# A change to a kernel

A Trainium2 kernel in Tile for eight cores. Each change is traced through the code before it is run; then its result is given, and at the end why.

## The inputs

From the reference program:

~~~python
kernel_name = 'mk_flamingo_gated_d1_seqx_r4_15021d'
~~~

The reference program's inputs, by name, type and shape, before any split over the cores:

~~~text
x: bfloat16 [4, 512, 512]
ctx_2048: bfloat16 [4, 512, 512]
g_xattn: bfloat16 [1]
g_ffn: bfloat16 [1]
L0_ffn_gamma: bfloat16 [512]
L0_ffn_beta: bfloat16 [512]
L0_ffn_mu: bfloat16 [512, 16, 128]
L0_ffn_scale: bfloat16 [1]
L0_ffn_W1: bfloat16 [16, 512, 128]
L0_ffn_b1: bfloat16 [16, 128]
L0_ffn_W2: bfloat16 [16, 128, 512]
L0_ffn_b2: bfloat16 [16, 512]
~~~

## The kernel

This version passes the check below.

~~~python
import concourse.tile as tile
from concourse import mybir
from concourse.libnrt import (
    PhysicalAddress,
    get_dma_mask_from_physical,
    logical_to_physical_core_id,
)
from concourse.masks import make_identity
BF = mybir.dt.bfloat16
F32 = mybir.dt.float32
ALU = mybir.AluOpType
ACT = mybir.ActivationFunctionType
AX = mybir.AxisListType
ENG = mybir.EngineType
MESH = ("core_a", "core_b")
EPS = 1e-5
MAGIC_FLOOR = 24576.0
def input_shard_spec():
    return {
        "x": (MESH, "hbm", None),
        "ctx_2048": (MESH, None, None),
        "L0_ffn_mu": (None, "hbm", None),
        "L0_ffn_W1": ("hbm", None, None),
        "L0_ffn_b1": ("hbm", None),
        "L0_ffn_W2": ("hbm", None, None),
        "L0_ffn_b2": ("hbm", None),
    }
def route(arm, rank):
    chip = arm.logical - arm.logical % 8
    phys = logical_to_physical_core_id(chip + rank, arm.node_id_4)
    pa = PhysicalAddress.from_phys(phys)
    mask = get_dma_mask_from_physical(arm.pa.phys, phys)
    return dict(pid=pa.pnc, routing_id=pa.rid, dma_engine_mask=mask)
def kernel(tc: tile.TileContext, ins: dict, outs: list) -> None:
    nc = tc.nc
    x_d, ctx_d = ins["x"], ins["ctx_2048"]
    mu_d = ins["L0_ffn_mu"]
    out = outs[0]
    V, S, G, T = nc.vector, nc.scalar, nc.gpsimd, nc.tensor
    with (
        tc.sbuf_pool(name="const", bufs=1) as cp,
        tc.sbuf_pool(name="wk", bufs=1) as wp,
        tc.psum_pool(name="ps", bufs=6) as pp,
        tc.psum_pool(name="pt", bufs=2) as ptp,
    ):
        e1s = cp.tile([128, 514], F32, name="e1s")
        e1r = cp.tile([128, 514], F32, name="e1r")
        snd = [cp.tile([128, 258], F32, name=f"snd{t}") for t in range(2)]
        rcv = [cp.tile([128, 258], F32, name=f"rcv{t}") for t in range(2)]
        yout = [cp.tile([128, 512], BF, name="yout0"), cp.tile([128, 256], BF, name="yout1"), cp.tile([128, 256], BF, name="yout2")]
        gat = [cp.tile([128, 8, 512], BF, name="gat0"), cp.tile([128, 8, 256], BF, name="gat1"), cp.tile([128, 8, 256], BF, name="gat2")]
        ctx_sb = wp.tile([128, 4, 512], BF, name="ctx_sb")
        x_sb = cp.tile([128, 2, 512], BF, name="x_sb")
        cv = ctx_d[0].rearrange("(nb p) k -> p nb k", p=128)
        nc.sync.dma_start(out=ctx_sb[:, 0:2], in_=cv[:, 0:2])
        nc.scalar.dma_start(out=x_sb[:], in_=x_d[0].rearrange("(p t) d -> p t d", t=2))
        nc.sync.dma_start(out=ctx_sb[:, 2:4], in_=cv[:, 2:4])
        sc3 = cp.tile([128, 3], BF, name="sc3")
        for i, k in enumerate(("g_xattn", "g_ffn", "L0_ffn_scale")):
            G.dma_start(out=sc3[:, i : i + 1], in_=ins[k][:].partition_broadcast(128))
        gam = cp.tile([128, 512], BF, name="gam")
        bet = cp.tile([128, 512], BF, name="bet")
        nc.sync.dma_start(out=gam[:], in_=ins["L0_ffn_gamma"][:].partition_broadcast(128))
        nc.sync.dma_start(out=bet[:], in_=ins["L0_ffn_beta"][:].partition_broadcast(128))
        b1r = wp.tile([8, 128], BF, name="b1r")
        nc.sync.dma_start(out=b1r[:], in_=ins["L0_ffn_b1"][:])
        mu = cp.tile([128, 4, 1024], BF, name="mu")
        nc.sync.dma_start(out=mu[:], in_=mu_d[:].rearrange("(c p) e s -> p c (e s)", p=128))
        W1 = cp.tile([128, 4, 8, 128], BF, name="W1")
        for c in range(4):
            nc.sync.dma_start(out=W1[:, c], in_=ins["L0_ffn_W1"][:, c * 128 : (c + 1) * 128].rearrange("e p h -> p e h"))
        W2 = cp.tile([128, 8, 512], BF, name="W2")
        nc.sync.dma_start(out=W2[:], in_=ins["L0_ffn_W2"][:].rearrange("e p d -> p e d"))
        b2b = cp.tile([128, 4, 512], BF, name="b2b")
        b2r = cp.tile([1, 4, 512], BF, name="b2r")
        b2v = ins["L0_ffn_b2"][:].rearrange("(e two) d -> two e d", two=2)
        nc.sync.dma_start(out=b2r[:], in_=b2v[1:2])
        nc.sync.dma_start(out=b2b[:], in_=b2v[0].partition_broadcast(128))
        ident = cp.tile([128, 128], BF, name="ident")
        make_identity(nc, ident[:])
        ones = cp.tile([128, 128], BF, name="ones")
        G.memset(ones[:], 1.0)
        identf = cp.tile([128, 128], F32, name="identf")
        G.tensor_copy(identf[:], ident[:])
        nhalf = cp.tile([128, 8], F32, name="nhalf")
        G.memset(nhalf[:], -0.5)
        XW = cp.tile([128, 4, 8, 132], BF, name="XW")
        G.memset(XW[:, :, :, 128:129], 1.0)
        def rsqrt(o, i):
            G.tensor_tensor(o, i, nhalf[:, 0 : i.shape[-1]], ALU.pow)
        th = cp.tile([128, 2], F32, name="th")
        S.activation(th[:], sc3[:, 0:2], ACT.Tanh)
        with tc.collective(
            replica_groups=[list(range(8))],
            shared_outs=[e1r[:], rcv[0][:], rcv[1][:], gat[0][:], gat[1][:], gat[2][:]],
            sems=6,
        ) as cc:
            amw = wp.tile([128, 16], BF, name="amw")
            for g in range(2):
                V.tensor_reduce(amw[:, g * 8 : g * 8 + 8], ctx_sb[:, 2 * g : 2 * g + 2].rearrange("p a (b k) -> p (a b) k", k=128), AX.X, ALU.max, apply_absolute_value=True)
            pa = ptp.tile([16, 128], BF, name="pa", tag="pt")
            T.transpose(pa[:], amw[:], ident[:])
            amc = wp.tile([16, 1], BF, name="amc")
            V.tensor_reduce(amc[:], pa[:], AX.X, ALU.max)
            pb = pp.tile([128, 16], F32, name="pb", tag="ps")
            T.matmul(pb[:], amc[:].to_broadcast([16, 128]), ident[0:16, 0:16], start=True, stop=True)
            st = wp.tile([128, 2, 6], F32, name="st")
            mv = wp.tile([128, 2, 2], F32, name="mv")
            for t in range(2):
                V.bn_stats(st[:, t], x_sb[:, t])
                V.bn_aggr(mv[:, t], st[:, t])
            rs = wp.tile([128, 2], F32, name="rs")
            V.tensor_scalar(rs[:], mv[:, :, 1], EPS, None, ALU.add)
            rsqrt(rs[:], rs[:])
            safw = wp.tile([128, 16], F32, name="safw")
            V.tensor_scalar(safw[:], pb[:], 1e-6, None, ALU.max)
            scw = wp.tile([128, 16], F32, name="scw")
            V.reciprocal(scw[:], safw[:])
            V.tensor_scalar(scw[:], scw[:], 448.0, None, ALU.mult)
            dqw = wp.tile([128, 16], F32, name="dqw")
            V.tensor_scalar(dqw[:], safw[:], th[:, 0:1], 1.0 / 448.0, ALU.mult, ALU.mult)
            qw = wp.tile([128, 4, 512], F32, name="qw")
            pw = wp.tile([128, 4, 512], F32, name="pw")
            rw = wp.tile([128, 4, 512], BF, name="rw")
            def quant_w(nb):
                for kb in range(4):
                    i = nb * 4 + kb
                    S.activation(qw[:, nb, kb * 128 : (kb + 1) * 128], ctx_sb[:, nb, kb * 128 : (kb + 1) * 128], ACT.Copy, scale=scw[:, i : i + 1])
                S.activation(pw[:, nb], qw[:, nb], ACT.Abs, scale=1048576.0)
                V.tensor_scalar(pw[:, nb], pw[:, nb], MAGIC_FLOOR, None, ALU.max)
                V.tensor_tensor(qw[:, nb], pw[:, nb], qw[:, nb], ALU.add)
                G.tensor_tensor(rw[:, nb], pw[:, nb], qw[:, nb], ALU.subtract)
            xc = wp.tile([128, 2, 512], F32, name="xc")
            for t in range(2):
                V.tensor_scalar(xc[:, t], x_sb[:, t], mv[:, t, 0:1], None, ALU.subtract)
            quant_w(0)
            am = wp.tile([128, 8], F32, name="am")
            V.tensor_reduce(am[:], xc[:].rearrange("p a (b k) -> p (a b) k", k=128), AX.X, ALU.max, apply_absolute_value=True)
            saf = wp.tile([128, 8], F32, name="saf")
            scx = wp.tile([128, 8], F32, name="scx")
            dqx = wp.tile([128, 8], F32, name="dqx")
            for t in range(2):
                V.tensor_scalar(saf[:, t * 4 : t * 4 + 4], am[:, t * 4 : t * 4 + 4], rs[:, t : t + 1], 1e-4, ALU.mult, ALU.max)
            V.reciprocal(scx[:], saf[:])
            for t in range(2):
                V.tensor_scalar(scx[:, t * 4 : t * 4 + 4], scx[:, t * 4 : t * 4 + 4], rs[:, t : t + 1], 448.0, ALU.mult, ALU.mult)
            V.tensor_scalar(dqx[:], saf[:], 1.0 / 448.0, None, ALU.mult)
            quant_w(1)
            qx = wp.tile([128, 8, 128], F32, name="qx")
            px = wp.tile([128, 8, 128], F32, name="px")
            wx = wp.tile([128, 8, 128], F32, name="wx")
            rx = wp.tile([128, 8, 128], BF, name="rx")
            xT = wp.tile([128, 4, 256], BF, name="xT")
            xcb = xc[:].rearrange("p a (b k) -> p (a b) k", k=128)
            def quant_x(t):
                sl = slice(t * 4, t * 4 + 4)
                V.tensor_tensor(qx[:, sl], xcb[:, sl], scx[:, sl].unsqueeze(2).to_broadcast([128, 4, 128]), ALU.mult)
                S.activation(px[:, sl], qx[:, sl], ACT.Abs, scale=1048576.0)
                V.scalar_tensor_tensor(wx[:, sl], px[:, sl], MAGIC_FLOOR, qx[:, sl], ALU.max, ALU.add)
                V.scalar_tensor_tensor(rx[:, sl], px[:, sl], MAGIC_FLOOR, wx[:, sl], ALU.max, ALU.subtract)
                for i in range(t * 4, t * 4 + 4):
                    V.tensor_scalar(rx[:, i], rx[:, i], dqx[:, i : i + 1], None, ALU.mult)
                pt = ptp.tile([128, 4, 128], BF, name="ptx", tag="pt")
                for kb in range(4):
                    T.transpose(pt[:, kb], rx[:, t * 4 + kb], ident[:])
                S.activation(xT[:, :, t * 128 : (t + 1) * 128], pt[:], ACT.Copy)
            quant_w(2)
            quant_x(0)
            quant_w(3)
            wT = wp.tile([128, 4, 512], BF, name="wT")
            for kb in range(4):
                pt = ptp.tile([128, 512], BF, name="ptw", tag="pt")
                for nb in range(4):
                    T.transpose(pt[:, nb * 128 : (nb + 1) * 128], rw[:, nb, kb * 128 : (kb + 1) * 128], ident[:])
                V.tensor_tensor(
                    wT[:, kb].rearrange("p (a b) -> p a b", b=128),
                    pt[:].rearrange("p (a b) -> p a b", b=128),
                    dqw[:].rearrange("p (a b) -> p b a", b=4)[:, kb].unsqueeze(2).to_broadcast([128, 4, 128]),
                    ALU.mult,
                )
            x1 = cp.tile([128, 2, 512], F32, name="x1")
            st2 = wp.tile([128, 2, 6], F32, name="st2")
            mv2 = wp.tile([128, 2, 2], F32, name="mv2")
            r2 = wp.tile([128, 2], F32, name="r2")
            ssq = wp.tile([128, 2], F32, name="ssq")
            rn = cp.tile([128, 2], F32, name="rn")
            junk = wp.tile([128, 512], BF, name="junk")
            xg = wp.tile([128, 2, 512], F32, name="xg")
            xl = cp.tile([128, 2, 512], BF, name="xl")
            e1v = e1s[:, 0:512].bitcast(BF).rearrange("p (c n) -> p c n", c=4)
            def tile_ln(t):
                pm = pp.tile([128, 512], F32, name="pm", tag="ps")
                T.matmul(pm[:], ident[:], x_sb[:, t], start=True, stop=False)
                for kb in range(4):
                    T.matmul(pm[:], xT[:, kb, t * 128 : (t + 1) * 128], wT[:, kb], start=False, stop=kb == 3)
                V.bn_stats(st2[:, t], pm[:])
                V.bn_aggr(mv2[:, t], st2[:, t])
                V.tensor_scalar(r2[:, t : t + 1], mv2[:, t, 1:2], 1.0 + EPS, EPS * EPS, ALU.mult, ALU.add)
                rsqrt(r2[:, t : t + 1], r2[:, t : t + 1])
                V.scalar_tensor_tensor(xg[:, t], pm[:], mv2[:, t, 0:1], gam[:], ALU.subtract, ALU.mult)
                S.activation(x1[:, t], pm[:], ACT.Copy)
                V.scalar_tensor_tensor(xl[:, t], xg[:, t], r2[:, t : t + 1], bet[:], ALU.mult, ALU.add)
                S.activation(junk[:], xl[:, t], ACT.Square, accum_out=ssq[:, t : t + 1])
                V.tensor_scalar(rn[:, t : t + 1], ssq[:, t : t + 1], 1e-24, None, ALU.max)
                rsqrt(rn[:, t : t + 1], rn[:, t : t + 1])
                V.tensor_scalar(rn[:, t : t + 1], rn[:, t : t + 1], sc3[:, 2:3], None, ALU.mult)
                pt = ptp.tile([128, 4, 128], BF, name="ptn", tag="pt")
                for c in range(4):
                    T.transpose(pt[:, c], xl[:, t, c * 128 : (c + 1) * 128], ident[:])
                S.activation(e1v[:, :, t * 128 : (t + 1) * 128], pt[:], ACT.Copy)
            tile_ln(0)
            quant_x(1)
            tile_ln(1)
            V.tensor_copy(e1s[:, 512:514], rn[:])
            for arm in tc.SwitchCoreId([ENG.Pool], n=128):
                r = arm.logical % 8
                cc.remote_dma(e1r[:], e1s[:], remote_sem=cc.sems[0], **route(arm, r ^ 1))
            cc.wait_inc(cc.sems[0], 16, acquire=[e1r[:]])
            e1w = e1r[:, 0:512].bitcast(BF).rearrange("p (c n) -> p c n", c=4)
            rnp = e1r[:, 512:514]
            musq = wp.tile([128, 4, 1024], BF, name="musq")
            for c in range(4):
                S.activation(musq[:, c], mu[:, c], ACT.Square)
            pn = pp.tile([128, 8], F32, name="pn", tag="ps")
            for s in range(8):
                for c in range(4):
                    T.matmul(pn[:, s : s + 1], musq[:, c, s * 128 : (s + 1) * 128], ones[:, 0:1], start=c == 0, stop=c == 3)
            rmu = wp.tile([128, 8], F32, name="rmu")
            V.tensor_scalar(rmu[:], pn[:], 1e-24, None, ALU.max)
            rsqrt(rmu[:], rmu[:])
            rmb = wp.tile([128, 1024], F32, name="rmb")
            for g in range(2):
                pr = pp.tile([128, 4, 128], F32, name="pr", tag="ps")
                for j in range(4):
                    T.matmul(pr[:, j], rmu[:, g * 4 + j : g * 4 + j + 1].to_broadcast([128, 128]), identf[:], start=True, stop=True)
                S.activation(rmb[:, g * 512 : (g + 1) * 512], pr[:].rearrange("p a b -> p (a b)"), ACT.Copy)
            for c in range(4):
                for g in range(2):
                    sl = slice(g * 512, (g + 1) * 512)
                    (V if c < 2 else G).tensor_tensor(mu[:, c, sl], mu[:, c, sl], rmb[:, sl], ALU.mult)
            pb1 = ptp.tile([128, 8], BF, name="pb1", tag="pt")
            T.transpose(pb1[:], b1r[:], ident[0:8, 0:8])
            b1 = cp.tile([128, 8], F32, name="b1")
            V.tensor_copy(b1[:], pb1[:])
            EA = cp.tile([128, 4, 1024], BF, name="EA")
            rsum2 = wp.tile([128, 4, 2], F32, name="rsum2")
            rsum = cp.tile([128, 4], F32, name="rsum")
            def lhs(nt, c):
                return (e1v, e1w)[nt // 2][:, c, (nt % 2) * 128 : (nt % 2 + 1) * 128]
            def proj(nt):
                for g in range(2):
                    px_ = pp.tile([128, 4, 128], F32, name="pxw", tag="ps")
                    for c in range(4):
                        T.matmul(px_[:], lhs(nt, c), W1[:, c, g * 4 : g * 4 + 4], start=c == 0, stop=c == 3)
                    nc.any.tensor_copy(XW[:, nt, g * 4 : g * 4 + 4, 0:128], px_[:])
            def logits(nt):
                sc = rn[:, nt : nt + 1] if nt < 2 else rnp[:, nt - 2 : nt - 1]
                for g in range(2):
                    pl = pp.tile([128, 512], F32, name="pl", tag="ps")
                    for c in range(4):
                        T.matmul(pl[:], lhs(nt, c), mu[:, c, g * 512 : (g + 1) * 512], start=c == 0, stop=c == 3)
                    S.activation(EA[:, nt, g * 512 : (g + 1) * 512], pl[:], ACT.Exp, scale=sc, accum_out=rsum2[:, nt, g : g + 1])
            EB = cp.tile([128, 8, 512], BF, name="EB")
            def flip(s):
                pt = ptp.tile([128, 512], BF, name="ptE", tag="pt")
                for nt in range(4):
                    T.transpose(pt[:, nt * 128 : (nt + 1) * 128], EA[:, nt, s * 128 : (s + 1) * 128], ident[:])
                V.tensor_copy(EB[:, s], pt[:])
            proj(0)
            proj(1)
            logits(0)
            logits(1)
            logits(2)
            logits(3)
            gd = wp.tile([128, 1], F32, name="gd")
            S.activation(gd[:], rsum2[:, 3, 1:2], ACT.Gelu)
            proj(2)
            proj(3)
            V.tensor_tensor(rsum[:], rsum2[:, :, 0], rsum2[:, :, 1], ALU.add)
            V.tensor_copy(snd[0][:, 256:258], rsum[:, 2:4])
            hs = wp.tile([128, 8, 128], BF, name="hs")
            rcs = wp.tile([128, 8], F32, name="rcs")
            hT = cp.tile([128, 8, 128], BF, name="hT")
            so = cp.tile([128, 8, 512], BF, name="so")
            def hidden(k):
                ph = pp.tile([128, 2, 130], F32, name="ph", tag="ps")
                for j in range(2):
                    e = 2 * k + j
                    for nt in range(4):
                        T.matmul(ph[:, j, 0:129], EA[:, nt, e * 128 : (e + 1) * 128], XW[:, nt, e, 0:129], start=nt == 0, stop=nt == 3)
                V.reciprocal(rcs[:, 2 * k : 2 * k + 2], ph[:, :, 128])
                pt = ptp.tile([128, 2, 128], BF, name="pth", tag="pt")
                for j in range(2):
                    e = 2 * k + j
                    V.tensor_scalar(hs[:, e], ph[:, j, 0:128], rcs[:, e : e + 1], None, ALU.mult)
                    T.transpose(pt[:, j], hs[:, e], ident[:])
                    S.activation(hT[:, e], pt[:, j], ACT.Gelu, bias=b1[:, e : e + 1])
            def slot_out(e):
                po = pp.tile([128, 512], F32, name="po", tag="ps")
                if e % 2 == 0:
                    T.matmul(po[:], hT[:, e], W2[:, e], start=True, stop=True)
                    V.tensor_tensor(so[:, e], po[:], b2b[:, e // 2], ALU.add)
                else:
                    T.matmul(po[:], ones[0:1, 0:128], b2r[:, e // 2], start=True, stop=False)
                    T.matmul(po[:], hT[:, e], W2[:, e], start=False, stop=True)
                    S.activation(so[:, e], po[:], ACT.Copy)
            for k in range(4):
                hidden(k)
                flip(2 * k)
                flip(2 * k + 1)
            for e in range(8):
                slot_out(e)
            def combine(nt, lo=0, hi=512):
                pc = pp.tile([128, hi - lo], F32, name="pc", tag="ps")
                for s in range(8):
                    T.matmul(pc[:], EB[:, s, nt * 128 : (nt + 1) * 128], so[:, s, lo:hi], start=s == 0, stop=s == 7)
                return pc
            den = wp.tile([128, 2], F32, name="den")
            z = wp.tile([128, 2, 512], F32, name="z")
            for t in range(2):
                pc = combine(2 + t)
                nc.any.tensor_copy(snd[t][:, 0:256].bitcast(BF), pc[:])
                n = 258 if t == 0 else 256
                for arm in tc.SwitchCoreId([ENG.Pool], n=128):
                    r = arm.logical % 8
                    cc.remote_dma(rcv[t][:, 0:n], snd[t][:, 0:n], remote_sem=cc.sems[1 + t], **route(arm, r ^ 1))
            cc.wait_inc(cc.sems[1], 16, acquire=[rcv[0][:]])
            V.tensor_tensor(den[:], rsum[:, 0:2], rcv[0][:, 256:258], ALU.add)
            V.reciprocal(den[:], den[:])
            V.tensor_scalar(den[:], den[:], th[:, 1:2], None, ALU.mult)
            V.scalar_tensor_tensor(z[:, 0], rcv[0][:, 0:256].bitcast(BF), den[:, 0:1], x1[:, 0], ALU.mult, ALU.add)
            pc = combine(0)
            V.scalar_tensor_tensor(yout[0][:], pc[:], den[:, 0:1], z[:, 0], ALU.mult, ALU.add)
            cc.wait_inc(cc.sems[2], 16, acquire=[rcv[1][:]])
            V.scalar_tensor_tensor(z[:, 1], rcv[1][:, 0:256].bitcast(BF), den[:, 1:2], x1[:, 1], ALU.mult, ALU.add)
            for i in range(2):
                pc = combine(1, i * 256, i * 256 + 256)
                V.scalar_tensor_tensor(yout[1 + i][:], pc[:], den[:, 1:2], z[:, 1, i * 256 : i * 256 + 256], ALU.mult, ALU.add)
            o = out[:].rearrange("b n d -> (b n d)").rearrange("(r p t d) -> p r t d", r=8, p=128, t=2)
            parts = [o[:, :, 0, :], o[:, :, 1, 0:256], o[:, :, 1, 256:512]]
            for arm in tc.SwitchCoreId([ENG.Pool, ENG.SP], n=128):
                r = arm.logical % 8
                for i in range(3):
                    if r:
                        cc.remote_dma(gat[i][:, r], yout[i][:], remote_sem=cc.sems[3 + i], **route(arm, 0))
                    else:
                        nc.sync.dma_start(out=parts[i][:, 0], in_=yout[i][:])
                        cc.wait_inc(cc.sems[3 + i], 3 * 16 + 4 * 8, acquire=[gat[i][:]])
                        nc.sync.dma_start(out=parts[i][:, 1:8], in_=gat[i][:, 1:8])
~~~

## The check

Each version is built for the chip and then run in the instruction-level simulator with its race detector on. The run must end, and the outputs must be finite and agree with the reference within bounds. A version can fail by a data race, a semaphore race, a deadlock, NaN or inf, wrong values, a read of memory that it has not written, or a refusal by the build. The simulator fills memory that was never written with NaN and refuses most reads of bytes that still belong to an earlier tile. Tile gives a tile its slot at its first write; tiles of one tag take their slots in the order in which the code first writes them, while other ready work may be reordered; a deadlock over slots is found when the kernel is built.

## Change 1, to the kernel above

~~~diff
--- before.py
+++ after.py
@@ -18,7 +18,7 @@
 def input_shard_spec():
     return {
         "x": (MESH, "hbm", None),
-        "ctx_2048": (MESH, None, None),
+        "ctx_2048": (MESH, "hbm", None),
         "L0_ffn_mu": (None, "hbm", None),
         "L0_ffn_W1": ("hbm", None, None),
         "L0_ffn_b1": ("hbm", None),
@@ -36,36 +36,43 @@
     x_d, ctx_d = ins["x"], ins["ctx_2048"]
     mu_d = ins["L0_ffn_mu"]
     out = outs[0]
+    order = tc.manual_schedule(engines={ENG.PE, ENG.Activation, ENG.DVE, ENG.Pool})
     V, S, G, T = nc.vector, nc.scalar, nc.gpsimd, nc.tensor
     with (
         tc.sbuf_pool(name="const", bufs=1) as cp,
         tc.sbuf_pool(name="wk", bufs=1) as wp,
         tc.psum_pool(name="ps", bufs=6) as pp,
         tc.psum_pool(name="pt", bufs=2) as ptp,
+        order,
     ):
+        wTs = cp.tile([128, 4, 256], BF, name="wTs")
+        wT = cp.tile([128, 2, 4, 256], BF, name="wT")
         e1s = cp.tile([128, 514], F32, name="e1s")
         e1r = cp.tile([128, 514], F32, name="e1r")
         snd = [cp.tile([128, 258], F32, name=f"snd{t}") for t in range(2)]
         rcv = [cp.tile([128, 258], F32, name=f"rcv{t}") for t in range(2)]
         yout = [cp.tile([128, 512], BF, name="yout0"), cp.tile([128, 256], BF, name="yout1"), cp.tile([128, 256], BF, name="yout2")]
         gat = [cp.tile([128, 8, 512], BF, name="gat0"), cp.tile([128, 8, 256], BF, name="gat1"), cp.tile([128, 8, 256], BF, name="gat2")]
-        ctx_sb = wp.tile([128, 4, 512], BF, name="ctx_sb")
+        warm = wp.tile([128, 4], F32, name="warm")
+        V.memset(warm[:], 0.0)
+        ctx_sb = wp.tile([128, 2, 512], BF, name="ctx_sb")
         x_sb = cp.tile([128, 2, 512], BF, name="x_sb")
-        cv = ctx_d[0].rearrange("(nb p) k -> p nb k", p=128)
-        nc.sync.dma_start(out=ctx_sb[:, 0:2], in_=cv[:, 0:2])
+        nc.sync.dma_start(out=ctx_sb[:], in_=ctx_d[0].rearrange("(nb p) k -> p nb k", p=128))
         nc.scalar.dma_start(out=x_sb[:], in_=x_d[0].rearrange("(p t) d -> p t d", t=2))
-        nc.sync.dma_start(out=ctx_sb[:, 2:4], in_=cv[:, 2:4])
+        S.activation(warm[:, 0:1], warm[:, 1:2], ACT.Tanh)
         sc3 = cp.tile([128, 3], BF, name="sc3")
         for i, k in enumerate(("g_xattn", "g_ffn", "L0_ffn_scale")):
             G.dma_start(out=sc3[:, i : i + 1], in_=ins[k][:].partition_broadcast(128))
+        mu = cp.tile([128, 4, 1024], BF, name="mu")
+        muv = mu_d[:].rearrange("(c p) e s -> p c (e s)", p=128)
+        for c in range(2):
+            nc.sync.dma_start(out=mu[:, 2 * c : 2 * c + 2], in_=muv[:, 2 * c : 2 * c + 2])
         gam = cp.tile([128, 512], BF, name="gam")
         bet = cp.tile([128, 512], BF, name="bet")
         nc.sync.dma_start(out=gam[:], in_=ins["L0_ffn_gamma"][:].partition_broadcast(128))
         nc.sync.dma_start(out=bet[:], in_=ins["L0_ffn_beta"][:].partition_broadcast(128))
         b1r = wp.tile([8, 128], BF, name="b1r")
         nc.sync.dma_start(out=b1r[:], in_=ins["L0_ffn_b1"][:])
-        mu = cp.tile([128, 4, 1024], BF, name="mu")
-        nc.sync.dma_start(out=mu[:], in_=mu_d[:].rearrange("(c p) e s -> p c (e s)", p=128))
         W1 = cp.tile([128, 4, 8, 128], BF, name="W1")
         for c in range(4):
             nc.sync.dma_start(out=W1[:, c], in_=ins["L0_ffn_W1"][:, c * 128 : (c + 1) * 128].rearrange("e p h -> p e h"))
@@ -78,106 +85,148 @@
         nc.sync.dma_start(out=b2b[:], in_=b2v[0].partition_broadcast(128))
         ident = cp.tile([128, 128], BF, name="ident")
         make_identity(nc, ident[:])
+        nhalf = cp.tile([128, 8], F32, name="nhalf")
+        G.memset(nhalf[:], -0.5)
         ones = cp.tile([128, 128], BF, name="ones")
         G.memset(ones[:], 1.0)
         identf = cp.tile([128, 128], F32, name="identf")
         G.tensor_copy(identf[:], ident[:])
-        nhalf = cp.tile([128, 8], F32, name="nhalf")
-        G.memset(nhalf[:], -0.5)
         XW = cp.tile([128, 4, 8, 132], BF, name="XW")
         G.memset(XW[:, :, :, 128:129], 1.0)
         def rsqrt(o, i):
             G.tensor_tensor(o, i, nhalf[:, 0 : i.shape[-1]], ALU.pow)
         th = cp.tile([128, 2], F32, name="th")
-        S.activation(th[:], sc3[:, 0:2], ACT.Tanh)
         with tc.collective(
             replica_groups=[list(range(8))],
-            shared_outs=[e1r[:], rcv[0][:], rcv[1][:], gat[0][:], gat[1][:], gat[2][:]],
-            sems=6,
+            shared_outs=[wT[:], e1r[:], rcv[0][:], rcv[1][:], gat[0][:], gat[1][:], gat[2][:]],
+            sems=7,
         ) as cc:
-            amw = wp.tile([128, 16], BF, name="amw")
-            for g in range(2):
-                V.tensor_reduce(amw[:, g * 8 : g * 8 + 8], ctx_sb[:, 2 * g : 2 * g + 2].rearrange("p a (b k) -> p (a b) k", k=128), AX.X, ALU.max, apply_absolute_value=True)
-            pa = ptp.tile([16, 128], BF, name="pa", tag="pt")
+            amw = wp.tile([128, 8], BF, name="amw")
+            V.tensor_reduce(amw[:], ctx_sb[:].rearrange("p a (b k) -> p (a b) k", k=128), AX.X, ALU.max, apply_absolute_value=True)
+            pa = ptp.tile([8, 128], BF, name="pa", tag="pt")
             T.transpose(pa[:], amw[:], ident[:])
-            amc = wp.tile([16, 1], BF, name="amc")
-            V.tensor_reduce(amc[:], pa[:], AX.X, ALU.max)
-            pb = pp.tile([128, 16], F32, name="pb", tag="ps")
-            T.matmul(pb[:], amc[:].to_broadcast([16, 128]), ident[0:16, 0:16], start=True, stop=True)
             st = wp.tile([128, 2, 6], F32, name="st")
             mv = wp.tile([128, 2, 2], F32, name="mv")
-            for t in range(2):
-                V.bn_stats(st[:, t], x_sb[:, t])
-                V.bn_aggr(mv[:, t], st[:, t])
             rs = wp.tile([128, 2], F32, name="rs")
-            V.tensor_scalar(rs[:], mv[:, :, 1], EPS, None, ALU.add)
-            rsqrt(rs[:], rs[:])
-            safw = wp.tile([128, 16], F32, name="safw")
-            V.tensor_scalar(safw[:], pb[:], 1e-6, None, ALU.max)
-            scw = wp.tile([128, 16], F32, name="scw")
-            V.reciprocal(scw[:], safw[:])
-            V.tensor_scalar(scw[:], scw[:], 448.0, None, ALU.mult)
-            dqw = wp.tile([128, 16], F32, name="dqw")
-            V.tensor_scalar(dqw[:], safw[:], th[:, 0:1], 1.0 / 448.0, ALU.mult, ALU.mult)
-            qw = wp.tile([128, 4, 512], F32, name="qw")
-            pw = wp.tile([128, 4, 512], F32, name="pw")
-            rw = wp.tile([128, 4, 512], BF, name="rw")
-            def quant_w(nb):
-                for kb in range(4):
-                    i = nb * 4 + kb
-                    S.activation(qw[:, nb, kb * 128 : (kb + 1) * 128], ctx_sb[:, nb, kb * 128 : (kb + 1) * 128], ACT.Copy, scale=scw[:, i : i + 1])
-                S.activation(pw[:, nb], qw[:, nb], ACT.Abs, scale=1048576.0)
-                V.tensor_scalar(pw[:, nb], pw[:, nb], MAGIC_FLOOR, None, ALU.max)
-                V.tensor_tensor(qw[:, nb], pw[:, nb], qw[:, nb], ALU.add)
-                G.tensor_tensor(rw[:, nb], pw[:, nb], qw[:, nb], ALU.subtract)
             xc = wp.tile([128, 2, 512], F32, name="xc")
-            for t in range(2):
-                V.tensor_scalar(xc[:, t], x_sb[:, t], mv[:, t, 0:1], None, ALU.subtract)
-            quant_w(0)
+            xcb = xc[:].rearrange("p a (b k) -> p (a b) k", k=128)
             am = wp.tile([128, 8], F32, name="am")
-            V.tensor_reduce(am[:], xc[:].rearrange("p a (b k) -> p (a b) k", k=128), AX.X, ALU.max, apply_absolute_value=True)
             saf = wp.tile([128, 8], F32, name="saf")
             scx = wp.tile([128, 8], F32, name="scx")
             dqx = wp.tile([128, 8], F32, name="dqx")
-            for t in range(2):
-                V.tensor_scalar(saf[:, t * 4 : t * 4 + 4], am[:, t * 4 : t * 4 + 4], rs[:, t : t + 1], 1e-4, ALU.mult, ALU.max)
-            V.reciprocal(scx[:], saf[:])
-            for t in range(2):
-                V.tensor_scalar(scx[:, t * 4 : t * 4 + 4], scx[:, t * 4 : t * 4 + 4], rs[:, t : t + 1], 448.0, ALU.mult, ALU.mult)
-            V.tensor_scalar(dqx[:], saf[:], 1.0 / 448.0, None, ALU.mult)
-            quant_w(1)
             qx = wp.tile([128, 8, 128], F32, name="qx")
             px = wp.tile([128, 8, 128], F32, name="px")
             wx = wp.tile([128, 8, 128], F32, name="wx")
             rx = wp.tile([128, 8, 128], BF, name="rx")
+            dgx = wp.tile([128, 8, 128], BF, name="dgx")
             xT = wp.tile([128, 4, 256], BF, name="xT")
-            xcb = xc[:].rearrange("p a (b k) -> p (a b) k", k=128)
-            def quant_x(t):
+            def x_stats(t):
+                V.bn_stats(st[:, t], x_sb[:, t])
+            def x_center(t):
+                V.bn_aggr(mv[:, t], st[:, t])
+                V.tensor_scalar(rs[:, t : t + 1], mv[:, t, 1:2], EPS, None, ALU.add)
+                rsqrt(rs[:, t : t + 1], rs[:, t : t + 1])
+                V.tensor_scalar(xc[:, t], x_sb[:, t], mv[:, t, 0:1], None, ALU.subtract)
+            def x_max(t):
                 sl = slice(t * 4, t * 4 + 4)
-                V.tensor_tensor(qx[:, sl], xcb[:, sl], scx[:, sl].unsqueeze(2).to_broadcast([128, 4, 128]), ALU.mult)
+                V.tensor_reduce(am[:, sl], xcb[:, sl], AX.X, ALU.max, apply_absolute_value=True)
+            def x_scale(t):
+                sl = slice(t * 4, t * 4 + 4)
+                V.tensor_scalar(saf[:, sl], am[:, sl], rs[:, t : t + 1], 1e-4, ALU.mult, ALU.max)
+                V.reciprocal(scx[:, sl], saf[:, sl])
+                V.tensor_scalar(scx[:, sl], scx[:, sl], rs[:, t : t + 1], 448.0, ALU.mult, ALU.mult)
+                V.tensor_scalar(dqx[:, sl], saf[:, sl], 1.0 / 448.0, None, ALU.mult)
+            def x_q(t):
+                sl = slice(t * 4, t * 4 + 4)
+                if t == 0:
+                    V.tensor_tensor(qx[:, sl], xcb[:, sl], scx[:, sl].unsqueeze(2).to_broadcast([128, 4, 128]), ALU.mult)
+                else:
+                    for i in range(4, 8):
+                        S.activation(qx[:, i], xcb[:, i], ACT.Copy, scale=scx[:, i : i + 1])
                 S.activation(px[:, sl], qx[:, sl], ACT.Abs, scale=1048576.0)
+            def x_round(t, eng):
+                sl = slice(t * 4, t * 4 + 4)
                 V.scalar_tensor_tensor(wx[:, sl], px[:, sl], MAGIC_FLOOR, qx[:, sl], ALU.max, ALU.add)
                 V.scalar_tensor_tensor(rx[:, sl], px[:, sl], MAGIC_FLOOR, wx[:, sl], ALU.max, ALU.subtract)
+            def x_diag(t):
                 for i in range(t * 4, t * 4 + 4):
-                    V.tensor_scalar(rx[:, i], rx[:, i], dqx[:, i : i + 1], None, ALU.mult)
-                pt = ptp.tile([128, 4, 128], BF, name="ptx", tag="pt")
+                    G.tensor_scalar(dgx[:, i], ident[:], dqx[:, i : i + 1], None, ALU.mult)
+            def x_flip(t):
+                pt = pp.tile([128, 4, 128], F32, name="ptx", tag="ps")
                 for kb in range(4):
-                    T.transpose(pt[:, kb], rx[:, t * 4 + kb], ident[:])
+                    T.matmul(pt[:, kb], rx[:, t * 4 + kb], dgx[:, t * 4 + kb], start=True, stop=True)
                 S.activation(xT[:, :, t * 128 : (t + 1) * 128], pt[:], ACT.Copy)
-            quant_w(2)
-            quant_x(0)
-            quant_w(3)
-            wT = wp.tile([128, 4, 512], BF, name="wT")
+            x_stats(0)
+            amc = wp.tile([8, 1], BF, name="amc")
+            V.tensor_reduce(amc[:], pa[:], AX.X, ALU.max)
+            pb = pp.tile([128, 8], F32, name="pb", tag="ps")
+            T.matmul(pb[:], amc[:].to_broadcast([8, 128]), ident[0:8, 0:8], start=True, stop=True)
+            x_center(0)
+            safw = wp.tile([128, 8], F32, name="safw")
+            V.tensor_scalar(safw[:], pb[:], 1e-6, None, ALU.max)
+            scw = wp.tile([128, 8], F32, name="scw")
+            V.reciprocal(scw[:], safw[:])
+            V.tensor_scalar(scw[:], scw[:], 448.0, None, ALU.mult)
+            qw = wp.tile([128, 2, 512], F32, name="qw")
+            pw = wp.tile([128, 2, 512], F32, name="pw")
+            ww = wp.tile([128, 2, 512], F32, name="ww")
+            rw = wp.tile([128, 2, 512], BF, name="rw")
             for kb in range(4):
-                pt = ptp.tile([128, 512], BF, name="ptw", tag="pt")
-                for nb in range(4):
-                    T.transpose(pt[:, nb * 128 : (nb + 1) * 128], rw[:, nb, kb * 128 : (kb + 1) * 128], ident[:])
+                sl = slice(kb * 128, (kb + 1) * 128)
+                V.tensor_scalar(qw[:, 0, sl], ctx_sb[:, 0, sl], scw[:, kb : kb + 1], None, ALU.mult)
+                S.activation(qw[:, 1, sl], ctx_sb[:, 1, sl], ACT.Copy, scale=scw[:, 4 + kb : 5 + kb])
+                if kb == 2:
+                    S.activation(pw[:, 0], qw[:, 0], ACT.Abs, scale=1048576.0)
+            S.activation(pw[:, 1], qw[:, 1], ACT.Abs, scale=1048576.0)
+            x_max(0)
+            V.scalar_tensor_tensor(ww[:, 0], pw[:, 0], MAGIC_FLOOR, qw[:, 0], ALU.max, ALU.add)
+            V.scalar_tensor_tensor(rw[:, 0], pw[:, 0], MAGIC_FLOOR, ww[:, 0], ALU.max, ALU.subtract)
+            V.scalar_tensor_tensor(ww[:, 1], pw[:, 1], MAGIC_FLOOR, qw[:, 1], ALU.max, ALU.add)
+            V.scalar_tensor_tensor(rw[:, 1], pw[:, 1], MAGIC_FLOOR, ww[:, 1], ALU.max, ALU.subtract)
+            S.activation(th[:], sc3[:, 0:2], ACT.Tanh)
+            dqw = wp.tile([128, 8], F32, name="dqw")
+            V.tensor_scalar(dqw[:], safw[:], th[:, 0:1], 1.0 / 448.0, ALU.mult, ALU.mult)
+            x_scale(0)
+            x_diag(0)
+            x_q(0)
+            ptw = [ptp.tile([128, 2, 2, 128], BF, name=f"ptw{g}", tag="pt") for g in range(2)]
+            for nb in range(2):
+                for kb in range(4):
+                    T.transpose(ptw[kb // 2][:, kb % 2, nb], rw[:, nb, kb * 128 : (kb + 1) * 128], ident[:])
+            dqv = dqw[:].rearrange("p (a b) -> p b a", b=4)
+            for g in range(2):
                 V.tensor_tensor(
-                    wT[:, kb].rearrange("p (a b) -> p a b", b=128),
-                    pt[:].rearrange("p (a b) -> p a b", b=128),
-                    dqw[:].rearrange("p (a b) -> p b a", b=4)[:, kb].unsqueeze(2).to_broadcast([128, 4, 128]),
+                    wTs[:, 2 * g : 2 * g + 2].rearrange("p a (b k) -> p a b k", k=128),
+                    ptw[g][:],
+                    dqv[:, 2 * g : 2 * g + 2].unsqueeze(3).to_broadcast([128, 2, 2, 128]),
                     ALU.mult,
                 )
+            for arm in tc.SwitchCoreId([ENG.Pool], n=128):
+                r = arm.logical % 8
+                for to in (r ^ 1, r):
+                    cc.remote_dma(wT[:, r % 2], wTs[:], remote_sem=cc.sems[6], **route(arm, to))
+            x_round(0, V)
+            x_flip(0)
+            musq = wp.tile([128, 4, 1024], BF, name="musq")
+            for c in range(2):
+                S.activation(musq[:, c], mu[:, c], ACT.Square)
+            x_stats(1)
+            x_center(1)
+            x_max(1)
+            x_scale(1)
+            x_diag(1)
+            x_q(1)
+            x_round(1, V)
+            for c in range(2, 4):
+                S.activation(musq[:, c], mu[:, c], ACT.Square)
+            pn = pp.tile([128, 8], F32, name="pn", tag="ps")
+            for s in range(8):
+                for c in range(4):
+                    T.matmul(pn[:, s : s + 1], musq[:, c, s * 128 : (s + 1) * 128], ones[:, 0:1], start=c == 0, stop=c == 3)
+            rmu = wp.tile([128, 8], F32, name="rmu")
+            V.tensor_scalar(rmu[:], pn[:], 1e-24, None, ALU.max)
+            rsqrt(rmu[:], rmu[:])
+            cc.wait_inc(cc.sems[6], 32, acquire=[wT[:]])
             x1 = cp.tile([128, 2, 512], F32, name="x1")
             st2 = wp.tile([128, 2, 6], F32, name="st2")
             mv2 = wp.tile([128, 2, 2], F32, name="mv2")
@@ -188,63 +237,65 @@
             xg = wp.tile([128, 2, 512], F32, name="xg")
             xl = cp.tile([128, 2, 512], BF, name="xl")
             e1v = e1s[:, 0:512].bitcast(BF).rearrange("p (c n) -> p c n", c=4)
-            def tile_ln(t):
+            pms = {}
+            def attend(t):
                 pm = pp.tile([128, 512], F32, name="pm", tag="ps")
+                pms[t] = pm
                 T.matmul(pm[:], ident[:], x_sb[:, t], start=True, stop=False)
                 for kb in range(4):
-                    T.matmul(pm[:], xT[:, kb, t * 128 : (t + 1) * 128], wT[:, kb], start=False, stop=kb == 3)
+                    T.matmul(pm[:], xT[:, kb, t * 128 : (t + 1) * 128], wT[:, :, kb], start=False, stop=kb == 3)
+            def ln_a(t):
+                pm = pms[t]
                 V.bn_stats(st2[:, t], pm[:])
                 V.bn_aggr(mv2[:, t], st2[:, t])
                 V.tensor_scalar(r2[:, t : t + 1], mv2[:, t, 1:2], 1.0 + EPS, EPS * EPS, ALU.mult, ALU.add)
                 rsqrt(r2[:, t : t + 1], r2[:, t : t + 1])
                 V.scalar_tensor_tensor(xg[:, t], pm[:], mv2[:, t, 0:1], gam[:], ALU.subtract, ALU.mult)
                 S.activation(x1[:, t], pm[:], ACT.Copy)
+            def ln_b(t):
                 V.scalar_tensor_tensor(xl[:, t], xg[:, t], r2[:, t : t + 1], bet[:], ALU.mult, ALU.add)
-                S.activation(junk[:], xl[:, t], ACT.Square, accum_out=ssq[:, t : t + 1])
-                V.tensor_scalar(rn[:, t : t + 1], ssq[:, t : t + 1], 1e-24, None, ALU.max)
-                rsqrt(rn[:, t : t + 1], rn[:, t : t + 1])
-                V.tensor_scalar(rn[:, t : t + 1], rn[:, t : t + 1], sc3[:, 2:3], None, ALU.mult)
                 pt = ptp.tile([128, 4, 128], BF, name="ptn", tag="pt")
                 for c in range(4):
                     T.transpose(pt[:, c], xl[:, t, c * 128 : (c + 1) * 128], ident[:])
                 S.activation(e1v[:, :, t * 128 : (t + 1) * 128], pt[:], ACT.Copy)
-            tile_ln(0)
-            quant_x(1)
-            tile_ln(1)
-            V.tensor_copy(e1s[:, 512:514], rn[:])
-            for arm in tc.SwitchCoreId([ENG.Pool], n=128):
-                r = arm.logical % 8
-                cc.remote_dma(e1r[:], e1s[:], remote_sem=cc.sems[0], **route(arm, r ^ 1))
-            cc.wait_inc(cc.sems[0], 16, acquire=[e1r[:]])
-            e1w = e1r[:, 0:512].bitcast(BF).rearrange("p (c n) -> p c n", c=4)
-            rnp = e1r[:, 512:514]
-            musq = wp.tile([128, 4, 1024], BF, name="musq")
-            for c in range(4):
-                S.activation(musq[:, c], mu[:, c], ACT.Square)
-            pn = pp.tile([128, 8], F32, name="pn", tag="ps")
-            for s in range(8):
-                for c in range(4):
-                    T.matmul(pn[:, s : s + 1], musq[:, c, s * 128 : (s + 1) * 128], ones[:, 0:1], start=c == 0, stop=c == 3)
-            rmu = wp.tile([128, 8], F32, name="rmu")
-            V.tensor_scalar(rmu[:], pn[:], 1e-24, None, ALU.max)
-            rsqrt(rmu[:], rmu[:])
+                S.activation(junk[:], xl[:, t], ACT.Square, accum_out=ssq[:, t : t + 1])
+            def ln_c(t):
+                V.tensor_scalar(rn[:, t : t + 1], ssq[:, t : t + 1], 1e-24, None, ALU.max)
+                rsqrt(rn[:, t : t + 1], rn[:, t : t + 1])
+                V.tensor_scalar(rn[:, t : t + 1], rn[:, t : t + 1], sc3[:, 2:3], None, ALU.mult)
             rmb = wp.tile([128, 1024], F32, name="rmb")
-            for g in range(2):
+            def mu_row(g):
                 pr = pp.tile([128, 4, 128], F32, name="pr", tag="ps")
                 for j in range(4):
                     T.matmul(pr[:, j], rmu[:, g * 4 + j : g * 4 + j + 1].to_broadcast([128, 128]), identf[:], start=True, stop=True)
                 S.activation(rmb[:, g * 512 : (g + 1) * 512], pr[:].rearrange("p a b -> p (a b)"), ACT.Copy)
-            for c in range(4):
-                for g in range(2):
-                    sl = slice(g * 512, (g + 1) * 512)
-                    (V if c < 2 else G).tensor_tensor(mu[:, c, sl], mu[:, c, sl], rmb[:, sl], ALU.mult)
+            def mu_scale(eng, c, g):
+                sl = slice(g * 512, (g + 1) * 512)
+                eng.tensor_tensor(mu[:, c, sl], mu[:, c, sl], rmb[:, sl], ALU.mult)
+            attend(0)
+            mu_row(0)
+            ln_a(0)
+            mu_scale(G, 2, 0)
+            mu_row(1)
+            x_flip(1)
+            ln_b(0)
+            attend(1)
+            mu_scale(V, 0, 0)
+            mu_scale(V, 1, 0)
+            ln_c(0)
+            mu_scale(G, 3, 0)
+            ln_a(1)
+            mu_scale(G, 2, 1)
+            mu_scale(V, 0, 1)
+            mu_scale(V, 1, 1)
             pb1 = ptp.tile([128, 8], BF, name="pb1", tag="pt")
             T.transpose(pb1[:], b1r[:], ident[0:8, 0:8])
             b1 = cp.tile([128, 8], F32, name="b1")
-            V.tensor_copy(b1[:], pb1[:])
             EA = cp.tile([128, 4, 1024], BF, name="EA")
             rsum2 = wp.tile([128, 4, 2], F32, name="rsum2")
             rsum = cp.tile([128, 4], F32, name="rsum")
+            e1w = e1r[:, 0:512].bitcast(BF).rearrange("p (c n) -> p c n", c=4)
+            rnp = e1r[:, 512:514]
             def lhs(nt, c):
                 return (e1v, e1w)[nt // 2][:, c, (nt % 2) * 128 : (nt % 2 + 1) * 128]
             def proj(nt):
@@ -252,7 +303,11 @@
                     px_ = pp.tile([128, 4, 128], F32, name="pxw", tag="ps")
                     for c in range(4):
                         T.matmul(px_[:], lhs(nt, c), W1[:, c, g * 4 : g * 4 + 4], start=c == 0, stop=c == 3)
-                    nc.any.tensor_copy(XW[:, nt, g * 4 : g * 4 + 4, 0:128], px_[:])
+                    o_ = XW[:, nt, g * 4 : g * 4 + 4, 0:128]
+                    if g == 0 or nt < 2:
+                        S.activation(o_, px_[:], ACT.Copy)
+                    else:
+                        V.tensor_copy(o_, px_[:])
             def logits(nt):
                 sc = rn[:, nt : nt + 1] if nt < 2 else rnp[:, nt - 2 : nt - 1]
                 for g in range(2):
@@ -267,13 +322,21 @@
                     T.transpose(pt[:, nt * 128 : (nt + 1) * 128], EA[:, nt, s * 128 : (s + 1) * 128], ident[:])
                 V.tensor_copy(EB[:, s], pt[:])
             proj(0)
+            ln_b(1)
+            ln_c(1)
+            V.tensor_copy(e1s[:, 512:514], rn[:])
+            for arm in tc.SwitchCoreId([ENG.Pool], n=128):
+                r = arm.logical % 8
+                cc.remote_dma(e1r[:], e1s[:], remote_sem=cc.sems[0], **route(arm, r ^ 1))
+            mu_scale(V, 3, 1)
+            V.tensor_copy(b1[:], pb1[:])
+            logits(0)
             proj(1)
-            logits(0)
             logits(1)
+            cc.wait_inc(cc.sems[0], 16, acquire=[e1r[:]])
             logits(2)
             logits(3)
-            gd = wp.tile([128, 1], F32, name="gd")
-            S.activation(gd[:], rsum2[:, 3, 1:2], ACT.Gelu)
+            S.activation(warm[:, 2:3], warm[:, 1:2], ACT.Gelu)
             proj(2)
             proj(3)
             V.tensor_tensor(rsum[:], rsum2[:, :, 0], rsum2[:, :, 1], ALU.add)
@@ -282,17 +345,20 @@
             rcs = wp.tile([128, 8], F32, name="rcs")
             hT = cp.tile([128, 8, 128], BF, name="hT")
             so = cp.tile([128, 8, 512], BF, name="so")
-            def hidden(k):
+            def hid_a(k):
                 ph = pp.tile([128, 2, 130], F32, name="ph", tag="ps")
                 for j in range(2):
                     e = 2 * k + j
                     for nt in range(4):
                         T.matmul(ph[:, j, 0:129], EA[:, nt, e * 128 : (e + 1) * 128], XW[:, nt, e, 0:129], start=nt == 0, stop=nt == 3)
                 V.reciprocal(rcs[:, 2 * k : 2 * k + 2], ph[:, :, 128])
+                for j in range(2):
+                    e = 2 * k + j
+                    V.tensor_scalar(hs[:, e], ph[:, j, 0:128], rcs[:, e : e + 1], None, ALU.mult)
+            def hid_b(k):
                 pt = ptp.tile([128, 2, 128], BF, name="pth", tag="pt")
                 for j in range(2):
                     e = 2 * k + j
-                    V.tensor_scalar(hs[:, e], ph[:, j, 0:128], rcs[:, e : e + 1], None, ALU.mult)
                     T.transpose(pt[:, j], hs[:, e], ident[:])
                     S.activation(hT[:, e], pt[:, j], ACT.Gelu, bias=b1[:, e : e + 1])
             def slot_out(e):
@@ -304,12 +370,30 @@
                     T.matmul(po[:], ones[0:1, 0:128], b2r[:, e // 2], start=True, stop=False)
                     T.matmul(po[:], hT[:, e], W2[:, e], start=False, stop=True)
                     S.activation(so[:, e], po[:], ACT.Copy)
-            for k in range(4):
-                hidden(k)
-                flip(2 * k)
-                flip(2 * k + 1)
-            for e in range(8):
-                slot_out(e)
+            hid_a(0)
+            hid_a(1)
+            flip(0)
+            flip(1)
+            hid_b(0)
+            hid_a(2)
+            flip(2)
+            hid_b(1)
+            hid_a(3)
+            flip(3)
+            slot_out(0)
+            hid_b(2)
+            slot_out(1)
+            flip(4)
+            slot_out(2)
+            hid_b(3)
+            slot_out(3)
+            flip(5)
+            slot_out(4)
+            slot_out(5)
+            flip(6)
+            slot_out(6)
+            slot_out(7)
+            flip(7)
             def combine(nt, lo=0, hi=512):
                 pc = pp.tile([128, hi - lo], F32, name="pc", tag="ps")
                 for s in range(8):
@@ -319,7 +403,7 @@
             z = wp.tile([128, 2, 512], F32, name="z")
             for t in range(2):
                 pc = combine(2 + t)
-                nc.any.tensor_copy(snd[t][:, 0:256].bitcast(BF), pc[:])
+                S.activation(snd[t][:, 0:256].bitcast(BF), pc[:], ACT.Copy)
                 n = 258 if t == 0 else 256
                 for arm in tc.SwitchCoreId([ENG.Pool], n=128):
                     r = arm.logical % 8
~~~

### Trace

1. Hunks in order.
   - `ctx_2048` becomes sharded over "hbm".
   - `tc.manual_schedule` fixes program order on PE, Activation, DVE and Pool.
   - New `wTs` and `wT[128,2,4,256]`; `ctx_sb` halves; `warm` is added; the `mu` loads split in two and move up; `nhalf` moves up.
   - `shared_outs` gains `wT`, and sems go 6 to 7.
   - The weight quantization covers 8 blocks. The x path is split into helpers with `dgx` and a matmul flip (tag "ps"). `ptw` becomes two tiles (tag "pt"). A `wT` exchange uses `sems[6]`. `musq`/`pn`/`rmu` move up.
   - `tile_ln` is split into attend, ln_a, ln_b and ln_c; `mu_scale` calls are interleaved.
   - `proj` copies name engines; the e1 exchange moves between projections; `gd` gives way to `warm`.
   - `hidden` is split and interleaved with flips and slot outputs; the `snd` copy goes to Activation.

2. Sharding. Does `wT[:, r % 2]` match the shard a core holds? The previous load had nb=4, 512 rows; the new one has nb=2, 256 rows. The output view `(r p t d)` with r=8, and x sharded by MESH then hbm, put the hbm index in the low bit of r. So even ranks hold nb 0,1 and odd ranks nb 2,3. The rhs `wT[:, :, kb]` is [128,2,256], 512 columns, half first, which reproduces the old column order.

3. Block scales. `amw[p, nb*4+kb]` is [128,8]; `pa` is [8,128]; `amc` is [8,1]; the matmul with K=8 gives `pb[128,8]`. `scw` indices are `kb` for nb 0 and `4+kb` for nb 1: 0, 2, 3 and 4, 6, 7 agree. `dqv` is [128,4,2] (kb, nb); slice g gives [128,2,2], broadcast over 128. `ptw[kb//2][:, kb%2, nb]` has the same axes, and `wTs` at `2g:2g+2` splits as (kb, nb, k). All consistent. Does `pw[:, 0]` read an unfinished `qw[:, 0]`? The Abs is written after the kb=2 multiply but before the kb=3 multiply on DVE. For kb=0,1,2, `qw[:, 0, 0:384]` is written; at kb==2 Activation reads `qw[:, 0]`, all 512 columns, and columns 384:512 are written only in trip kb=3.

4. Following that suspicion: is there any other writer of `qw[:, 0, 384:512]`? The loop body order is V multiply, S copy to `qw[:, 1]`, then `if kb == 2: S.activation(pw[:, 0], qw[:, 0], ACT.Abs, ...)`. `qw` is a fresh tile, `wp.tile([128, 2, 512], F32, name="qw")`, in a bufs=1 pool under its own name. Trip 3 runs `V.tensor_scalar(qw[:, 0, 384:512], ...)` after the read in program order. Dependencies are taken from access history as the code traces, so the read is not made to wait for a later write; instead the trip 3 write becomes a write after read and waits for the Abs. Activation is also in the manual order. So the Abs reads 128 columns that nobody has written: NaN fill in the simulator, or bytes of no valid tile. Its result `pw[:, 0, 384:512]` is not rewritten; `ww` and `rw` use it.

5. What does the simulator report? The tile received its slot at its first write, the kb=0 multiply, so the bytes belong to `qw`, but columns 384:512 were never written. The memory is filled with NaN. Abs of NaN gives NaN in `pw`; then `max(NaN, MAGIC_FLOOR)` might drop the NaN or carry it. The instruction reads never-written memory on every core and every schedule, since the trip 3 write is held behind it. Whether the check stops at the read or at the NaN it produces is a matter of label; the cause is the unwritten read.

6. The x path. `x_flip` computes rx^T times diag(dqx): out[k, token] = rx[token,k]·dqx[token], with both operands bf16 and four 128-column starts in one 2 KiB bank. Each start clears bits, not data, per the Trainium skill's PSUM page, and none accumulates later. `x_round(1)` comes before `x_flip(1)`; `dgx` is Pool on SBUF only, which is legal. The sign of `rx` and `rw` is negated in both, so the product stays positive.

7. Exchange. `sems[6]` receives one DMA from the peer and one from the core itself; 16 each makes 32, and the wait takes the total, so no partial count can satisfy it. The two write different halves of `wT`. `wTs` is never rewritten.

8. Slots and order. Tag "pt": pa, ptw0, ptw1, ptn0, pb1, ptn1, then flips interleaved with the `pth` tiles of `hid_b`. ptw1 needs pa, whose reader `amc` is earlier; ptn1 needs ptn0, read by the e1v copy earlier; pb1 is read by `b1` before flip(0). Tag "ps" with six: pb, ptx, pn, pm0, pr, pr, then ptx1 on pb's slot, already read by `safw`. No release lies after its need in program order, so the fixed orders do not close a cycle.

9. Later hunks. `mu_scale` covers c=0..3 for both g: G 2/0, V 0/0, V 1/0, G 3/0, G 2/1, V 0/1, V 1/1, V 3/1, all before `logits(0)`. `slot_out(2)` follows `hid_b(1)`, `slot_out(4)` follows `hid_b(2)`, `slot_out(6)` follows `hid_b(3)`, and `flip(7)` precedes `combine`. `warm` is fully memset before its reads. SBUF use of the quantization shrinks.

10. Weighing. The exchange, the slots and the shapes close. The Abs under `if kb == 2` reads columns 384:512 of `qw[:, 0]` one trip before their only writer, on every core and every schedule, early in the kernel. The forecast is a stop on a read of never-written memory; the NaN that the same read would bring is the nearest alternative label.

Verdict before the run: it reads memory that it has not written, or goes out of bounds (chance of passing: 4 in 100).

### Result

The version read memory that it had not written, or went out of bounds.

~~~text
concourse.bass_interp.WorkerFailure: Worker process crashed during simulation: 1 (exit code 1), 2 (exit code 1), 3 (exit code 1), 4 (exit code 1), 5 (exit code 1), 6 (exit code 1), 7 (exit code 1), 8 (exit code 1)
Worker 1 raised RuntimeError: Attempt to read data for sbuf tensor qw_202 (id: 56) accessed memory that's partially uninitialized
(The other workers' errors are in this exception's `raised`, and on stderr.)
~~~

## Trying a fix

Steps 3 and 4 of the trace found this fault. The uninitialized tensor `qw_202` is `qw`: under `if kb == 2`, the Abs reads all 512 columns of `qw[:, 0]`, while columns 384:512 are first written at kb = 3. The read has to follow that write, so the condition becomes `kb == 3`.

~~~diff
--- before.py
+++ after.py
@@ -176,5 +176,5 @@
                 V.tensor_scalar(qw[:, 0, sl], ctx_sb[:, 0, sl], scw[:, kb : kb + 1], None, ALU.mult)
                 S.activation(qw[:, 1, sl], ctx_sb[:, 1, sl], ACT.Copy, scale=scw[:, 4 + kb : 5 + kb])
-                if kb == 2:
+                if kb == 3:
                     S.activation(pw[:, 0], qw[:, 0], ACT.Abs, scale=1048576.0)
             S.activation(pw[:, 1], qw[:, 1], ACT.Abs, scale=1048576.0)
~~~

At kb = 3 the multiply into columns 384:512 of `qw[:, 0]` is traced before the Abs, so all 512 columns are written and the read waits for them. The Abs of `qw[:, 1]` already follows the loop. No tile, slot or count changes. The remaining risk is a second fault that the early stop hid: the exchange on `sems[6]` or the matmul flip through `dgx`. Chance of passing: 77 in 100.

The patched version passed the check.

The patched version passed, which confirms the cause. The patch cures the fault, since all 512 columns are written before the Abs reads them. It gives up the Abs's place ahead of the fourth Activation copy into `qw[:, 1]`. The run covers the exchange, the fixed orders and the flip through `dgx` only as parts of the whole version. The patched version was not run on a chip.

## Why change 1 failed

The check requires the bytes of `qw` that this Abs reads to be written before the read, and Tile takes dependencies from the order in which the code traces the accesses. Before the change, the Abs in `quant_w` followed its whole loop of four copies.

A chip would be harmed too (not run): 128 columns of `pw[:, 0]` would come from leftover SBUF contents, so `rw` could be rounded with a wrong magnitude.

The trace in hindsight. The forecast was right. Step 3's last sentences found the read before trip 3's write, and step 4 decided it.

Step 6 holds too: for `rx`, max(p, MAGIC_FLOOR) minus `wx`, and for `rw`, the same minus `ww`, give minus the rounded value, so the two negations cancel in the product.

The result settles step 5's doubt: the simulator stops at the read itself. The failing version was built before its simulation stopped, and a deadlock over slots is found by the build, so step 8's slots were tested in that respect. The stop left step 7, on the exchange, untested. The patched version's pass agrees with both steps, though it tests neither alone.

To carry over. When a whole-row read is moved into a loop that fills the row by column blocks, under a condition on the trip, list the columns written before the read in program order and compare them with the columns read.
